# Pool engine's indirect row gathers in the edge-convolution kernel: pacing of DMA issue with filler work

A Trainium2 kernel in raw Bass, reviewed for correctness before it was run.

## The reference

~~~python
import numpy as np
import jax
import jax.numpy as jnp
def _softmax(x, axis=-1):
    return jax.nn.softmax(x, axis=axis)
def _gelu(x):
    return jax.nn.gelu(x, approximate=True)
def _silu(x):
    return jax.nn.silu(x)
def _sigmoid(x):
    return jax.nn.sigmoid(x)
def _layernorm(x, axis=-1, eps=1e-05):
    m = jnp.mean(x, axis=axis, keepdims=True)
    v = jnp.var(x, axis=axis, keepdims=True)
    return (x - m) / jnp.sqrt(v + eps)
def _scatter_add(tgt, idx, src, axis=0):
    return tgt.at[idx].add(src)
def _segment_sum(src, seg, n):
    return jax.ops.segment_sum(src, seg, n)
kernel_name = 'mk_gnn_resnorm_d1_gnn_r8_6ab0a4'
def setup_inputs(seed: int=0):
    np.random.seed(seed)
    _w = jnp.asarray
    def _rec_inputs():
        import jax
        import jax.numpy as jnp
        _gk = jax.random.key(seed)
        x = -0.0005121 + 1.001 * jax.random.normal(jax.random.fold_in(_gk, 1), (6250, 64), jnp.float32)
        src = jax.random.randint(jax.random.fold_in(_gk, 2), (200000,), 0, 6250, jnp.int32)
        dst = jax.random.randint(jax.random.fold_in(_gk, 3), (200000,), 0, 6250, jnp.int32)
        _o = jnp.argsort(dst, stable=True)
        src = src[_o]
        dst = dst[_o]
        return (x, src, dst)
    x, src, dst = _rec_inputs()
    def _L0_gnn_setup():
        import jax, jax.numpy as jnp
        import numpy as np
        N_NODES = 6250
        N_EDGES = 100000
        IN_CH = 64
        HID = 128
        OUT_CH = 64
        BN_EPS = 1e-05
        key = jax.random.key(seed)
        k = jax.random.split(key, 6)
        x = jax.random.normal(k[0], (N_NODES, IN_CH), dtype=jnp.float32)
        edge_index = jax.random.randint(k[1], (2, N_EDGES), 0, N_NODES, dtype=jnp.int64)
        gamma = jnp.ones((IN_CH,), dtype=jnp.float32)
        beta = jnp.zeros((IN_CH,), dtype=jnp.float32)
        W1 = jax.random.normal(k[2], (2 * IN_CH, HID), dtype=jnp.float32) * 0.05
        b1 = jnp.zeros((HID,), dtype=jnp.float32)
        W2 = jax.random.normal(k[3], (HID, OUT_CH), dtype=jnp.float32) * 0.05
        b2 = jnp.zeros((OUT_CH,), dtype=jnp.float32)
        return {'x': x, 'edge_index': edge_index, 'gamma': gamma, 'beta': beta, 'W1': W1, 'b1': b1, 'W2': W2, 'b2': b2}
    _L0_gnn_all = _L0_gnn_setup()
    _L0_gnn_in = {k: v for k, v in _L0_gnn_all.items() if k in ('gamma', 'beta', 'W1', 'b1', 'W2', 'b2')}
    del _L0_gnn_all
    return {'x': x, 'src': src, 'dst': dst, 'L0_gnn_gamma': _L0_gnn_in['gamma'], 'L0_gnn_beta': _L0_gnn_in['beta'], 'L0_gnn_W1': _L0_gnn_in['W1'], 'L0_gnn_b1': _L0_gnn_in['b1'], 'L0_gnn_W2': _L0_gnn_in['W2'], 'L0_gnn_b2': _L0_gnn_in['b2']}
def reference(x, src, dst, L0_gnn_gamma, L0_gnn_beta, L0_gnn_W1, L0_gnn_b1, L0_gnn_W2, L0_gnn_b2):
    import jax
    import jax.numpy as jnp
    def _L0_gnn_ref(x, edge_index, gamma, beta, W1, b1, W2, b2):
        import jax, jax.numpy as jnp
        import numpy as np
        N_NODES = 6250
        N_EDGES = 100000
        IN_CH = 64
        HID = 128
        OUT_CH = 64
        BN_EPS = 1e-05
        mean = jnp.mean(x, axis=0)
        var = jnp.mean(jnp.square(x - mean), axis=0)
        xn = (x - mean) * jax.lax.rsqrt(var + BN_EPS) * gamma + beta
        src = edge_index[0]
        dst = edge_index[1]
        xi = xn[dst]
        xj = xn[src]
        feat = jnp.concatenate([xi, xj - xi], axis=-1)
        h = jax.nn.relu(feat @ W1 + b1)
        msg = h @ W2 + b2
        agg = jax.ops.segment_max(msg, dst, num_segments=N_NODES)
        agg = jnp.where(jnp.isfinite(agg), agg, 0.0)
        return jax.nn.relu(agg)
    edge_index = jnp.stack([src, dst])
    x = _layernorm(x + _L0_gnn_ref(x, edge_index, L0_gnn_gamma, L0_gnn_beta, L0_gnn_W1, L0_gnn_b1, L0_gnn_W2, L0_gnn_b2), axis=-1)
    return x
_drawn_inputs = setup_inputs
def setup_inputs(seed=0):
    import zlib
    import numpy as np
    out = dict(_drawn_inputs(seed))
    spreads = {'L0_gnn_gamma': (1.0, 0.2),
     'L0_gnn_beta': (0.0, 0.504),
     'L0_gnn_b1': (0.0, 0.1),
     'L0_gnn_b2': (0.0, 0.1)}
    factors = {}
    for name, (base, spread) in spreads.items():
        noise = np.random.default_rng([zlib.crc32(name.encode()), seed]).standard_normal(out[name].shape)
        drawn = base * np.exp(spread * noise) if base else spread * noise
        out[name] = jnp.asarray(drawn.astype(out[name].dtype))
    for name, factor in factors.items():
        out[name] = (out[name] * factor).astype(out[name].dtype)
    return out
~~~

## The kernel before

This version passed the check below.

Parts that the change does not touch are left out, as marked.

~~~python
import concourse.bass as bass
import concourse.mybir as mybir
import numpy as np
from contextlib import ExitStack
def edge_conv_program(nc, x, src, dst, gamma, beta, W1, b1, W2, b2, out):
    f32, i32, bf16 = mybir.dt.float32, mybir.dt.int32, mybir.dt.bfloat16
    ALU, ACT, AX = mybir.AluOpType, mybir.ActivationFunctionType, mybir.AxisListType
    P = 128
    N, C = x.shape
    E = src.shape[0]
    HID = W1.shape[1]
    C1 = C + 1
    TG = 4
    GE = TG * P
    WI = 2
    WE = WI * GE
    SL = 42
    NPC = 3
    SR = SL * NPC
    WB = 7
    NI = -(-E // (2 * WE)) * WI
    NW = -(-(NI // WI) // WB) * WB
    NI = NW * WI
    S = NW * WE
    BASE = (0, E - S)
    TILES = S // P
    SB = 112
    NB = TILES // SB
    PN, TN = P, -(-N // P)
    LR = N - (PN - 1) * TN
    XG = -(-TN // TG)
    TH = -(-TN // 2)
    AG = -(-TH // TG)
    AU = 2 * AG - (TN % 2 if TH % TG == 1 else 0)
    AS = 4
    NOH = 14
    AHEAD = 5
    PICKED = 28
    REST = 8
    NX = 12
    NXB = 8
    NS = 4
    LB = NW - WB
    GROUPS = [(w, w + WB) for w in range(0, LB, WB)] + [(LB, NW - 2), (NW - 2, NW - 1), (NW - 1, NW)]
    ROWS = 64 + SL
    SCALE = -(2.0 ** 112)
    EPS = 1e-5
    FAR = 1.0e6
    GT = -(-E // P)
    ND = 6
    assert C == 64 and HID == P and S <= E < 2 * S and TILES == NB * SB and 0 < LR < TN and PN * TN <= N + SL and TN == 2 * TH - 1 and NW <= P
    assert E - S >= 1 and 2 * S - E >= GE and SB % TG == 0
    total = PICKED * TN
    picked, fill, tiles = [], [], 0
    for k in range(NI):
        if tiles == (len(picked) + 1) * TN:
            picked.append(k + 1)
        want = total * max(k - 1, 0) // (NI - REST) - tiles
        fill.append(max(0, min(want, 9, (len(picked) + 1) * TN - tiles, total - tiles)))
        tiles += fill[k]
    ahead = [min(total, max(sum(fill[0:k + 1]) + AHEAD if k else 0, min(k, 2) * NOH // 2)) for k in range(NI + 1)]
    gathered = [k for k in range(NI) if k not in picked]
    ends = {w1 * WI + 2: (n, w0 % WB, w0 % WB + w1 - w0) for n, (w0, w1) in enumerate(GROUPS)}
    LAST = NI - 3
    first_step = [0] + [k + 1 for k in picked]
    assert len(picked) == PICKED and tiles == total and picked[-1] < LAST and GROUPS[-3][1] * WI + 2 == NI - 2
    assert all(ahead[k] - NOH <= sum(fill[0:k]) for k in range(NI + 1)) and all(fill[k] == 0 for k in range(2))
    def wide_rows(k):
        return k in gathered and gathered.index(k) >= NX
    def wide_slot(i):
        return (i + NX // 2) % NXB
    taken = [k for k in range(NI) if not wide_rows(k)]
    def sides(k):
        return 1 if k == 0 else 2
    def landed(g):
        return 16 * TG * sides(gathered[g])
    def wide_landed(i):
        return 16 * TG * 2 * (i // NXB + 1)
    keys_dram = nc.dram_tensor("keys_dram", [NW, 2 * WE], bf16, kind="Internal").ap()
    reset_dram = nc.dram_tensor("reset_dram", [NW, 2 * WE], bf16, kind="Internal").ap()
    a_dram = nc.dram_tensor("a_dram", [N + SL, NPC, HID], bf16, kind="Internal").ap()
    b_dram = nc.dram_tensor("b_dram", [P * TN, HID], f32, kind="Internal").ap()
    xp_dram = nc.dram_tensor("xp_dram", [N + SL, C], f32, kind="Internal").ap()
    ctx = ExitStack()
    with ctx:
        def sb(name, shape, dt=f32):
            return ctx.enter_context(nc.sbuf_tensor(name, shape, dt))
        def pb(name, shape, dt=f32):
            return ctx.enter_context(nc.psum_tensor(name, shape, dt))
        def sem(name):
            return ctx.enter_context(nc.semaphore(name))
        ident = sb("ident", [P, P])
        ones = sb("ones", [P, P])
        eps_col = sb("eps_col", [P, 1])
        part_col = sb("part_col", [P, 1])
        upper = sb("upper", [P, 1])
        slot0 = sb("slot0", [P, 1])
        slot_row = sb("slot_row", [P, SL])
        slot_rep = sb("slot_rep", [1, SR])
        slot_key = sb("slot_key", [P, 1])
        zeros = sb("zeros", [P, NPC * HID], bf16)
        zeros_f = sb("zeros_f", [P, C])
        src_t = sb("src_t", [P, 2 * NB * P], i32)
        src_ix = sb("src_ix", [P, NB, SB, 2], i32)
        dst_r = sb("dst_r", [NW, 2, WE + 2], i32)
        win_key = sb("win_key", [NW, 2])
        win_pick = sb("win_pick", [NW, 2])
        step_t = sb("step_t", [P, 2, WE + 1])
        order_col = sb("order_col", [NW, 1])
        last_key = sb("last_key", [P, NI, TG, 2])
        first_a = sb("first_a", [1, 2, NW + 1], i32)
        first_o = sb("first_o", [1, 2, NW + 1], i32)
        first_f = sb("first_f", [1, 2, NW + 1])
        span = sb("span", [1, 2, NW])
        order = sb("order", [1, 8])
        in_order = sb("in_order", [1, 1], i32)
        tail_ix = sb("tail_ix", [P, WB], i32)
        tail_f = sb("tail_f", [P, WB])
        tail_far = sb("tail_far", [P, WB])
        xtab = sb("xtab", [P, TN, NPC, C], bf16)
        late = sb("late", [P, 2 * TH * C])
        part = sb("part", [P, C])
        part_sq = sb("part_sq", [P, C])
        w_a = sb("w_a", [P, HID])
        w_b = sb("w_b", [P, HID])
        w_ab = sb("w_ab", [P, HID])
        w_xs = sb("w_xs", [P, HID])
        w2 = sb("w2", [HID, C])
        b1c = sb("b1c", [HID, 1])
        bias1 = sb("bias1", [HID, 1])
        b2b = sb("b2b", [P, C])
        gam = sb("gam", [P, 1])
        bet = sb("bet", [P, 1])
        bn = sb("bn", [P, 6])
        oh = sb("oh", [P, NOH, 2 * GE], bf16)
        node0 = sb("node0", [P, 1])
        minus_key = sb("minus_key", [P, 1])
        xb = sb("xb", [P, NXB, TG, 2, HID])
        kb = sb("kb", [P, NS, 2 * WE], bf16)
        rb = sb("rb", [P, NS, WE], bf16)
        aw = sb("aw", [SR, NS, 2, HID], bf16)
        hid = sb("hid", [HID, 2, 2, GE])
        runmax = sb("runmax", [P, 2, GE])
        xwin = sb("xwin", [ROWS, WB, C])
        bias2 = sb("bias2", [ROWS, WB, C])
        y = sb("y", [ROWS, WB, C])
        norm = sb("norm", [ROWS, 5, WB])
        best = sb("best", [P, 1 + N])
        pair_ix = sb("pair_ix", [P, 2], i32)
        dst_row = sb("dst_row", [1, P], i32)
        col_row = sb("col_row", [1, P], i32)
        msg = sb("msg", [C1, P])
        acc = sb("acc", [P, C1])
        xblk = sb("xblk", [P, C])
        cen_sq = sb("cen_sq", [P, C])
        nrm = sb("nrm", [P, 5])
        yblk = sb("yblk", [P, C])
        src_tv = src_t[:, :].rearrange("p (h b e) -> p h b e", h=2, b=NB)
        src_b = src_t[0:PN, 0:2 * GE]
        xn = late[:, :].rearrange("p (t c) -> p t c", c=C)
        xn_v = late[:, :].rearrange("p (q a) -> p q a", q=TH)
        xf = late[0:C, 0:2 * P]
        node_key = best[0:PN, 0:GE].bitcast(bf16)
        xg = best[:, GE:3 * GE].rearrange("p (u e) -> p u e", u=2)
        onehot = best[0:SR, 3 * GE:5 * GE].bitcast(bf16).rearrange("p (u h e) -> p u h e", u=2, h=2)
        pick = best[:, 5 * GE:5 * GE + 2 * TG * 2 * SL].rearrange("p (u n s) -> p u n s", u=2, s=SL)
        xp = best[:, 7 * GE:9 * GE].rearrange("p (h e) -> p h e", h=2)
        a_st = oh[:, :, :].rearrange("p n e -> p (n e)")[:, 0:2 * AS * TG * NPC * HID]\
            .rearrange("p (s t h w c) -> p s t h w c", s=AS, t=TG, h=2, w=NPC)
        rows = best[:, 10 * GE:10 * GE + 2 * TG * 2 * C1].rearrange("p (u n c) -> p u n c", u=2, c=C1)
        xs = xb[:, :, :, :, :].rearrange("p u t h c -> p (u t h c)").rearrange("p (u t h c) -> p u t h c", t=TG, h=2, c=C)
        a_slots = oh[:, :, :].rearrange("p n e -> p (n e)").bitcast(f32)[:, 0:AS * TG * NPC * HID]\
            .rearrange("p (s e) -> p s e", s=AS)
        b_st = [xb[:, NX // 2 + g, :, :, :] for g in range(2)] + \
            [a_slots[:, g, 0:TG * 2 * HID].rearrange("p (t h c) -> p t h c", t=TG, h=2) for g in (3, 0, 1, 2)] + [xb[:, NX // 2, :, :, :]]
        pair = xs[:, 0, 0, :, :]
        down = best[0:NW, 7 * GE:7 * GE + WE + 1].bitcast(bf16).rearrange("p (h e) -> p h e", h=2)
        a_rows = a_st[:, :, :, :, :, :].rearrange("p s t h w c -> p s (t h) (w c)")
        keys = hid[0:NW, 0, :, :].rearrange("p h e -> p (h e)").bitcast(bf16).rearrange("p (h e) -> p h e", h=2)
        reset = hid[0:NW, 1, :, :].rearrange("p h e -> p (h e)").bitcast(bf16).rearrange("p (h e) -> p h e", h=2)
        step = step_t[0:NW, :, :]
        sums = step_t[:, :, :].rearrange("p h e -> p (h e)")[0:ROWS, 0:WB * C].rearrange("p (w c) -> p w c", c=C)
        res, cen = part[:, :], part_sq[:, :]
        xt = best[:, 0:TH * PN]
        xt_v = xt.rearrange("p (q e) -> p q e", e=PN)
        fold = best[:, TH * PN:TH * PN + P]
        stat = best[:, TH * PN + P:TH * PN + P + 16]
        squares = kb[:, :, :].rearrange("p s e -> p (s e)").bitcast(f32)[:, 0:TH * PN]
        src_f = rb[:, :, :].rearrange("p s e -> p (s e)").bitcast(f32)[0:SB, 0:2 * NB * P]\
            .rearrange("p (h b e) -> p h b e", h=2, b=NB)
        last_r = best[0:NW, 8 * GE:8 * GE + 2 * WE].rearrange("p (h e) -> p h e", h=2)
        ps_x = pb("ps_x", [P, GE])
        ps_h = pb("ps_h", [HID, 2, GE])
        ps_mr = pb("ps_mr", [P, GE])
        ps_acc = pb("ps_acc", [P, GE])
        ps_g = pb("ps_g", [P, 2, GE])
        ps_k = pb("ps_k", [P, GE])
        acc_v = ps_acc[0:ROWS, 0:WB * C1].rearrange("p (w c) -> p w c", c=C1)
        slots_ps = ps_acc[:, GE - SL:GE]
        slots_v = slots_ps.rearrange("p (a n) -> p a n", a=1).to_broadcast([P, TG * 2, SL])
        ps_xt = [ps_x, ps_k]
        ps_a = [ps_x, ps_mr, ps_k, ps_g[:, 1, :]]
        ps_order = ps_acc[0:1, 0:1]
        node_keys_ps = ps_k[0:PN, :].bitcast(bf16)
        ps_sum = ps_g[:, 0, 0:1]
        ps_var = ps_g[:, 0, 1:2]
        ps_bias = ps_g[:, 0, 2:3]
        ps_slot = ps_mr[0:SR, 0:1]
        ps_tail = ps_mr[0:ROWS, 0:WB + 1]
        last_keys_ps = ps_acc[:, 0:TG * NW]
        ps_src = [ps_h[:, 0, :], ps_h[:, 1, :]]
        X_PARTS = [(0, 3 * TG), (3 * TG, TH)]
        SRC_GROUPS = [(1, 3), (3, 5), (5, NB)]
        LAST_GROUPS = [(i, h) for i in range(WI) for h in range(2)]
        consts_ready, ones_ready, zeros_ready = sem("consts_ready"), sem("ones_ready"), sem("zeros_ready")
        cols_ready = sem("cols_ready")
        x_hi, x_rest, x_mid, x_lo = sem("x_hi"), sem("x_rest"), sem("x_mid"), sem("x_lo")
        src_first, src_in, dst_in = sem("src_first"), sem("src_in"), sem("dst_in")
        x_in = [sem(f"x_in{n}") for n in range(2)]
        fold_sum_ready, warm, x_pads_ready, xt_pads_ready = sem("fold_sum_ready"), sem("warm"), sem("x_pads_ready"), sem("xt_pads_ready")
        win_in, par_in = sem("win_in"), sem("par_in")
        pads_ready = sem("pads_ready")
        src_f_ready, src_ps, src_ix_ready = sem("src_f_ready"), sem("src_ps"), sem("src_ix_ready")
        xt_ps, xt_sb = sem("xt_ps"), sem("xt_sb")
        part_ready, sum_ps, mean_ready, sq_ready, var_ps = sem("part_ready"), sem("sum_ps"), sem("mean_ready"), sem("sq_ready"), sem("var_ps")
        std_in, std_ready, fold_ready, bias_ps, weights_ready = sem("std_in"), sem("std_ready"), sem("fold_ready"), sem("bias_ps"), sem("weights_ready")
        keys_ready, reset_ready, step_ready = sem("keys_ready"), sem("reset_ready"), sem("step_ready")
        last_r_ready, last_ps, last_ready = sem("last_r_ready"), sem("last_ps"), sem("last_ready")
        order_ready, order_ps, flag_ready = sem("order_ready"), sem("order_ps"), sem("flag_ready")
        slot_ps, slot_key_ready = sem("slot_ps"), sem("slot_key_ready")
        firsts_ready, tail_ps, tail_ready = sem("firsts_ready"), sem("tail_ps"), sem("tail_ready")
        a_ps, a_hi, a_rest, a_mid, a_lo = sem("a_ps"), sem("a_hi"), sem("a_rest"), sem("a_mid"), sem("a_lo")
        a_out = [sem(f"a_out{s}") for s in range(AS)]
        b_ps, b_even, b_odd, b_first, b_out = sem("b_ps"), sem("b_even"), sem("b_odd"), sem("b_first"), sem("b_out")
        keys_out, xp_out = sem("keys_out"), sem("xp_out")
        dve_step = sem("dve_step")
        rows_in = [sem(f"rows_in{u}") for u in range(NX)]
        wide_in = [sem(f"wide_in{u}") for u in range(NXB)]
        wide_ps = sem("wide_ps")
        key_in = [sem(f"key_in{s}") for s in range(NS)]
        rst_in = [sem(f"rst_in{s}") for s in range(NS)]
        aw_in = [sem(f"aw_in{s}") for s in range(NS)]
        xwin_in = sem("xwin_in")
        src_b_in, node_key_ready, node_ps = sem("src_b_in"), sem("node_key_ready"), sem("node_ps")
        oh_ready, segment_ps = sem("oh_ready"), sem("segment_ps")
        distance, onehot_ready, pick_ready = sem("distance"), sem("onehot_ready"), sem("pick_ready")
        x_ps, x_sb = sem("x_ps"), sem("x_sb")
        hid_ps, hid_sb = sem("hid_ps"), sem("hid_sb")
        msg_ps, turn_ps, run_ready = sem("msg_ps"), sem("turn_ps"), sem("run_ready")
        rows_sb = sem("rows_sb")
        acc_ps, added = sem("acc_ps"), sem("added")
        end_step, end_sq, end_std, xwin_used = sem("end_step"), sem("end_sq"), sem("end_std"), sem("xwin_used")
        y_ready, y_out, tail_out = sem("y_ready"), sem("y_out"), sem("tail_out")
        g_in, g_pair_in, g_x_ps, g_x_sb = sem("g_in"), sem("g_pair_in"), sem("g_x_ps"), sem("g_x_sb")
        g_hid_ps, g_hid_sb, g_msg_ps, g_msg = sem("g_hid_ps"), sem("g_hid_sb"), sem("g_msg_ps"), sem("g_msg")
        g_col, g_merged, g_block, g_acc_ps, g_acc_sb = sem("g_col"), sem("g_merged"), sem("g_block"), sem("g_acc_ps"), sem("g_acc_sb")
        g_step, g_sq, g_std, g_x_in, g_y, g_out = sem("g_step"), sem("g_sq"), sem("g_std"), sem("g_x_in"), sem("g_y"), sem("g_out")
        block = ctx.enter_context(nc.Block())
        def overlapped(ap, start, rows_, width, stride):
            return bass.AP(tensor=ap.tensor, offset=start, ap=[[stride, rows_], [1, width]])
        def unit_tiles(u):
            return min(TG, (TN + 1 - u % 2) // 2 - u // 2 * TG)
        def node_blocks(eng, body):
            with eng.Fori(0, N // P) as b:
                body(b, b * P)
            if N % P:
                body(N // P, N - P)
        def edge_tiles(eng, body):
            with eng.Fori(0, E // P) as i:
                body(i, i * P)
            if E % P:
                body(E // P, E - P)
        @block.sync
        def _(sp):
            for h in range(2):
                tiles = src[BASE[h]:BASE[h] + S].rearrange("(b q e) -> q b e", q=SB, e=P)
                sp.dma_start(src_tv[0:SB, h, 0, :], tiles[:, 0, :]).then_inc(src_first, 16)
            nodes = x[0:(PN - 1) * TN, :].rearrange("(p t) c -> p t c", t=TN)
            rest = x[(PN - 1) * TN:N, :].rearrange("(p t) c -> p t c", p=1)
            for n, (q0, q1) in enumerate(X_PARTS):
                t0, t1 = 2 * q0, min(2 * q1, TN)
                if n == 1:
                    sp.wait_ge(x_pads_ready, 2)
# ... lines 284 to 309 left out
            sp.dma_start(xp_dram[N:N + SL, :], zeros_f[0:SL, :]).then_inc(xp_out, 16)
            sp.wait_ge(src_f_ready, 2)
            load_src(0)
            def load_keys(w):
                s = w % NS
                sp.dma_start(kb[0:SR, s, :], keys_dram[w:w + 1, :].to_broadcast([SR, 2 * WE])).then_inc(key_in[s], 16)
            def load_resets(w):
                s = w % NS
                pair = bass.AP(tensor=reset_dram.tensor, offset=w * 2 * WE, ap=[[WE, 2], [0, C], [1, WE]])
                sp.dma_start(rb[:, s, :], pair).then_inc(rst_in[s], 16)
            table = a_dram[0:PN * TN, :, :].rearrange("(p t) w c -> p t (w c)", t=TN)
            for g in range(AG):
                t0, t1 = 2 * g * TG, min(TN, 2 * g * TG + 2 * TG)
                sp.wait_ge(a_lo, min(2 * g + 2, AU))
                for p0, p1 in ((0, 112), (112, PN)):
                    sp.dma_start(table[p0:p1, t0:t1, :], a_rows[p0:p1, g % AS, 0:t1 - t0, :])\
                        .then_inc(a_out[g % AS], 16)
                if g == 4:
                    sp.wait_ge(keys_out, 48)
                    sp.wait_ge(sq_ready, 1)
                    load_keys(0)
                    sp.wait_ge(src_ix_ready, 5)
                    load_resets(0)
            b_table = b_dram.rearrange("(p t) c -> p t c", t=TN)
            for g in range(AG):
                t0, t1 = 2 * g * TG, min(TN, 2 * g * TG + 2 * TG)
                sp.wait_ge(b_even, g + 1)
                sp.wait_ge(b_odd, min(g + 1, AU - AG))
                for p0, p1 in ((0, 112), (112, PN)):
                    sp.dma_start(b_table[p0:p1, t0:t1, :], b_st[g][p0:p1, :, :, :].rearrange("p t h c -> p (t h) c")[:, 0:t1 - t0, :])\
                        .then_inc(b_first if g == 0 else b_out, 16)
            sp.wait_ge(flag_ready, 1)
            windowed = sp.value_load(in_order[0:1, 0:1], min_val=0, max_val=1)
            def starts(ap, last):
                _, firsts = nc.values_load_multi_w_load_instructions(
                    ap, engines=[mybir.EngineType.SP], min_val=0, max_val=last,
                    skip_runtime_bounds_check_because="in_order is set only where every start lies in 0..last")
                return firsts
            def load_table(w):
                s = w % NS
                firsts = starts(first_a[0:1, :, w], N)
                for h in range(2):
                    sp.dma_start(aw[:, s, h, :], a_dram[bass.ds(firsts[h], SL), :, :].rearrange("n w c -> (n w) c")).then_inc(aw_in[s], 16)
            def load_window(w):
                load_keys(w)
                load_table(w)
                load_resets(w)
            def load_nodes(b):
                if b > 0:
                    sp.wait_ge(xwin_used, b)
                for h in range(2):
                    firsts = starts(first_o[0:1, h, b * WB:(b + 1) * WB], N)
                    for p in range(WB):
                        sp.dma_start(xwin[h * 64:h * 64 + SL, p, :], xp_dram[bass.ds(firsts[p], SL), :]).then_inc(xwin_in, 16)
            def store_nodes(b):
                sp.wait_ge(y_ready, b + 1)
                for w in range(b * WB, (b + 1) * WB):
                    if w > 0:
                        sp.wait_ge(y_out, 32 * w)
                    firsts = starts(first_o[0:1, :, w], N - SL)
                    for h in range(2):
                        sp.dma_start(out[bass.ds(firsts[h], SL), :], y[h * 64:h * 64 + SL, w % WB, :]).then_inc(y_out, 16)
            with sp.If(windowed == 1):
                sp.wait_ge(weights_ready, 2)
                for s in range(AS):
                    sp.wait_ge(a_out[s], 32 * len(range(s, AG, AS)))
                load_table(0)
                for w in range(1, NS):
                    load_window(w)
                load_src(1)
                xw = 96 * (N // 96)
                sp.dma_start(xp_dram[0:xw, :].rearrange("(p t) c -> p (t c)", p=96),
                             x[0:xw, :].rearrange("(p t) c -> p (t c)", p=96)).then_inc(xp_out, 16)
                sp.dma_start(xp_dram[xw:N, :], x[xw:N, :]).then_inc(xp_out, 16)
                sp.wait_ge(xp_out, 48)
                load_nodes(0)
                segment = 2
                for w in range(NW):
                    sp.wait_ge(run_ready, (w + 1) * WI)
                    if w + NS < NW:
                        load_window(w + NS)
                    if segment < PICKED and (w + 1) * WI > first_step[segment - 1] - 5:
                        load_src(segment)
                        segment += 1
                    if w >= WB and w % WB == 1:
                        load_nodes(w // WB)
                    if w >= WB and w % WB == 2:
                        store_nodes(w // WB - 1)
                sp.wait_ge(y_out, 32 * LB)
                sp.wait_ge(tail_out, 16 * WB)
            with sp.Else():
                sp.wait_ge(xp_out, 16)
                sp.wait_ge(b_first, 32)
                sp.wait_ge(b_out, 32 * (AG - 1))
                sp.wait_ge(key_in[0], 16)
                sp.wait_ge(rst_in[0], 16)
                for s in range(AS):
                    sp.wait_ge(a_out[s], 32 * len(range(s, AG, AS)))
                def node_block(b, first):
                    sp.wait_ge(g_step, b * 6 + 2)
                    sp.dma_start(xblk[:, :], x[bass.ds(first, P), :]).then_inc(g_x_in, 16)
                    sp.wait_ge(g_y, b + 1)
                    sp.dma_start(out[bass.ds(first, P), :], yblk[:, :]).then_inc(g_out, 16)
                node_blocks(sp, node_block)
                sp.wait_ge(g_out, 16 + 16 * -(-N // P))
        @block.gpsimd
        def _(pool):
            pool.memset(ident[:, :], 0.0).then_inc(consts_ready, 1)
            pool.wait_ge(consts_ready, 1)
            pool.affine_select(out=ident[:, :], in_=ident[:, :], compare_op=ALU.not_equal, fill=1.0, base=0,
                               pattern=[[-1, P]], channel_multiplier=1).then_inc(consts_ready, 1)
            pool.iota(slot_row[:, :], pattern=[[1, SL]], base=1, channel_multiplier=0,
                      allow_small_or_imprecise_dtypes=True).then_inc(consts_ready, 1)
            pool.iota(slot_rep[:, :], pattern=[[1, SL], [0, NPC]], base=1, channel_multiplier=0,
                      allow_small_or_imprecise_dtypes=True).then_inc(consts_ready, 1)
            pool.iota(part_col[:, :], pattern=[[0, 1]], base=0, channel_multiplier=1,
                      allow_small_or_imprecise_dtypes=True).then_inc(consts_ready, 1)
            def gather(g):
                k = gathered[g]
                b, q = divmod(k * TG, SB)
                for t in range(TG):
                    for h in range(sides(k)):
                        pool.indirect_dma_start(xs[:, g, t, h, :], None, x[:, :],
                                                bass.IndirectOffsetOnAxis(ap=src_ix[:, b, q + t, h:h + 1], axis=0))\
                            .then_inc(rows_in[g], 16)
            def gather_wide(i):
                k = gathered[NX + i]
                u = wide_slot(i)
                if i == 0:
                    pool.wait_ge(b_first, 32)
                    pool.wait_ge(b_out, 32 * (AG - 1))
                if i >= NXB:
                    pool.wait_ge(wide_ps, i - NXB + 1)
                elif i >= NXB - NX // 2:
                    pool.wait_ge(x_ps, 2 * u + 2)
                b, q = divmod(k * TG, SB)
                for t in range(TG):
                    for h in range(2):
                        pool.indirect_dma_start(xb[:, u, t, h, :], None, b_dram[:, :],
                                                bass.IndirectOffsetOnAxis(ap=src_ix[:, b, q + t, h:h + 1], axis=0))\
                            .then_inc(wide_in[u], 16)
            pool.wait_ge(src_ix_ready, 2)
            for g in range(NX):
                gather(g)
            pool.wait_ge(flag_ready, 1)
            windowed = pool.value_load(in_order[0:1, 0:1], min_val=0, max_val=1)
            with pool.If(windowed == 1):
                pool.wait_ge(src_ix_ready, 5)
                for i in range(len(gathered) - NX):
                    gather_wide(i)
                def scatter(p):
                    pool.indirect_dma_start(out[:, :], bass.IndirectOffsetOnAxis(ap=tail_ix[0:ROWS, p:p + 1], axis=0),
                                            y[:, p, :], None, bounds_check=N - 1, oob_is_err=False).then_inc(tail_out, 16)
                pool.wait_ge(tail_ready, 1)
                pool.wait_ge(y_ready, LB // WB + 1)
                pool.wait_ge(y_out, 32 * LB)
                for p in range(WB - 2):
                    scatter(p)
                for p in range(WB - 2, WB):
                    pool.wait_ge(y_ready, len(GROUPS) - WB + p + 1)
                    scatter(p)
            with pool.Else():
                for u in range(NX):
                    pool.wait_ge(rows_in[u], landed(u))
                def edge_tile(i, first):
                    loaded = pool.to_reg(i * 48 + 48)
                    pool.wait_ge(src_ix_ready, 2)
                    pool.wait_ge(g_in, loaded)
                    for side in range(2):
                        pool.indirect_dma_start(pair[:, side, :], None, x[:, :],
                                                bass.IndirectOffsetOnAxis(ap=pair_ix[:, side:side + 1], axis=0)).then_inc(g_pair_in, 16)
                edge_tiles(pool, edge_tile)
        @block.scalar
        def _(act):
            act.wait_ge(pads_ready, 3)
            act.dma_start(first_a[:, 0, :], bass.AP(tensor=dst.tensor, offset=0, ap=[[0, 1], [WE, NW + 1], [1, 1]]),
                          allow_slow_non_contiguous=True).then_inc(win_in, 16)
            act.dma_start(first_a[:, 1, 0:NW], bass.AP(tensor=dst.tensor, offset=E - S, ap=[[0, 1], [WE, NW], [1, 1]]),
                          allow_slow_non_contiguous=True).then_inc(win_in, 16)
            for h in range(2):
                act.dma_start(w_b[h * C:(h + 1) * C, :], W1[C:2 * C, :]).then_inc(par_in, 16)
                act.dma_start(gam[h * C:(h + 1) * C, :], gamma.rearrange("(c a) -> c a", a=1)).then_inc(par_in, 16)
                act.dma_start(bet[h * C:(h + 1) * C, :], beta.rearrange("(c a) -> c a", a=1)).then_inc(par_in, 16)
                act.dma_start(w_a[h * C:(h + 1) * C, :], W1[0:C, :]).then_inc(par_in, 16)
            act.dma_start(w2[:, :], W2).then_inc(par_in, 16)
            act.dma_start(b1c[:, :], b1.rearrange("(c a) -> c a", a=1)).then_inc(par_in, 16)
            act.dma_start(b2b[:, :], b2.rearrange("(a c) -> a c", a=1).to_broadcast([P, C])).then_inc(par_in, 16)
            act.sem_inc(g_out, 16)
            act.sem_inc(g_acc_sb, 1)
            act.sem_inc(g_step, 6)
            act.wait_ge(ones_ready, 2)
            act.activation(bn[:, 2:3], eps_col[:, :], ACT.Sqrt).then_inc(warm, 1)
            for g in range(AG):
                q0, q1 = g * TG, min(TH, g * TG + TG)
                act.wait_ge(xt_ps, g + 1)
                act.activation(xt[:, q0 * PN:q1 * PN], ps_xt[g % 2][:, 0:(q1 - q0) * PN], ACT.Copy, accum_out=stat[:, g:g + 1])\
                    .then_inc(xt_sb, 1)
            act.wait_ge(mean_ready, 1)
            act.wait_ge(xt_pads_ready, 4)
            act.activation(squares, xt, ACT.Square, bias=stat[:, AG + 1:AG + 2], accum_out=stat[:, AG + 2:AG + 3]).then_inc(sq_ready, 1)
            def x_hi_piece(g):
                t0, t1 = g * TG, min(TN, g * TG + TG)
                act.activation(xtab[0:PN, t0:t1, 0, :], xn[0:PN, t0:t1, :], ACT.Copy).then_inc(x_hi, 1)
            for g in range(4):
                x_hi_piece(g)
            act.wait_ge(warm, 1)
            act.wait_ge(std_in, 1)
            act.activation(bn[:, 2:3], bn[:, 1:2], ACT.Sqrt).then_inc(std_ready, 1)
            def split_hi(u):
                n = unit_tiles(u)
                act.wait_ge(a_ps, u // 2 + 1)
                if u >= 2 * AS and u % 2 == 0:
                    act.wait_ge(a_out[u // 2 % AS], 32 * (u // (2 * AS)))
                act.activation(a_st[0:PN, u // 2 % AS, 0:n, u % 2, 0, :],
                               ps_a[u % 4][0:PN, 0:n * HID].rearrange("p (t c) -> p t c", c=HID), ACT.Copy).then_inc(a_hi, 1)
            def split_mid(u):
                n = unit_tiles(u)
                act.wait_ge(a_rest, u + 1)
                act.activation(a_st[0:PN, u // 2 % AS, 0:n, u % 2, 1, :],
                               ps_a[u % 4][0:PN, 0:n * HID].rearrange("p (t c) -> p t c", c=HID), ACT.Copy).then_inc(a_mid, 1)
            act.wait_ge(step_ready, 1)
            act.activation(down[:, :, :], step[:, :, :], ACT.Relu, scale=-1.0, accum_out=order_col[:, :]).then_inc(order_ready, 1)
            split_hi(0)
            for u in range(AU):
                if u + 1 < AU:
                    split_hi(u + 1)
                split_mid(u)
            for g in range(AG):
                n = min(TG, TH - g * TG)
                act.wait_ge(b_ps, g + 1)
                if g >= 2:
                    act.wait_ge(a_out[(AG + g - 2) % AS], 32 * len(range((AG + g - 2) % AS, AG, AS)))
                if g == AG - 1:
                    act.wait_ge(b_first, 32)
                act.activation(b_st[g][0:PN, 0:n, 0, :], ps_a[2 * (AG + g) % 4][0:PN, 0:n * HID].rearrange("p (t c) -> p t c", c=HID),
                               ACT.Copy).then_inc(b_even, 1)
            last_v = last_key[:, :, :, :].rearrange("p (w i) t h -> p t w i h", i=WI)
            def last_piece(n, i, h):
                act.wait_ge(last_ps, n + 1)
                act.activation(last_v[:, :, :, i, h], last_keys_ps.rearrange("p (t w) -> p t w", w=NW), ACT.Copy).then_inc(last_ready, 1)
            def node_keys(m):
                act.wait_ge(src_b_in, 32 * m + 32)
                if m > 0:
                    act.wait_ge(node_ps, m)
                act.activation(node_key, src_b, ACT.Identity, bias=node0[0:PN, :]).then_inc(node_key_ready, 1)
            def window_onehot(k):
                w, i = divmod(k, WI)
                s = w % NS
                if i == 0:
                    act.wait_ge(key_in[s], 16 * (w // NS + 1))
                act.activation(onehot[:, k % 2, :, :],
                               kb[0:SR, s, :].rearrange("p (h e) -> p h e", h=2)[:, :, i * GE:(i + 1) * GE],
                               ACT.Abs, bias=minus_key[0:SR, :]).then_inc(distance, 1)
                act.wait_ge(distance, k + 1)
                act.activation(onehot[:, k % 2, :, :], onehot[:, k % 2, :, :], ACT.Relu, bias=ones[0:SR, 0:1],
                               scale=-1.0).then_inc(onehot_ready, 1)
            act.wait_ge(cols_ready, 2)
            act.wait_ge(keys_out, 48)
            act.wait_ge(b_ps, AG)
            window_onehot(0)
            node_keys(0)
            for g in range(4, XG):
                x_hi_piece(g)
            act.wait_ge(weights_ready, 2)
            act.wait_ge(flag_ready, 1)
            windowed = act.value_load(in_order[0:1, 0:1], min_val=0, max_val=1)
            with act.If(windowed == 1):
# ... lines 577 to 1179 left out
_INS = ["x", "src", "dst", "L0_gnn_gamma", "L0_gnn_beta", "L0_gnn_W1", "L0_gnn_b1", "L0_gnn_W2", "L0_gnn_b2"]
def kernel(**inputs):
# ... lines 1182 to 1185 left out
    for name in _INS:
        a = np.ascontiguousarray(inputs[name])
        arrays[f"in_{name}"] = a
        args.append(nc.dram_tensor(f"in_{name}", a.shape, mybir.dt.from_np(a.dtype), kind="ExternalInput").ap())
    out = nc.dram_tensor("out_0", inputs["x"].shape, mybir.dt.float32, kind="ExternalOutput").ap()
# ... lines 1191 to 1194 left out
~~~

## The change

The change spaces out the indirect row gathers that the Pool engine issues, so that their descriptors reach the shared DMA queues at a steadier pace and the key, reset and table loads from the SP queue can get in between. After every `indirect_dma_start` in `gather` and `gather_wide`, the Pool engine clears a private scratch tensor `spacer` of `SPACE = 384` fp32 columns, which takes up a fixed short time. No other instruction uses `spacer`, so the data flow and all semaphore counts stay as they were.

~~~diff
--- before.py
+++ after.py
@@ -47,8 +47,9 @@
     EPS = 1e-5
     FAR = 1.0e6
     GT = -(-E // P)
     ND = 6
+    SPACE = 384
     assert C == 64 and HID == P and S <= E < 2 * S and TILES == NB * SB and 0 < LR < TN and PN * TN <= N + SL and TN == 2 * TH - 1 and NW <= P
     assert E - S >= 1 and 2 * S - E >= GE and SB % TG == 0
     total = PICKED * TN
     picked, fill, tiles = [], [], 0
@@ -154,8 +155,9 @@
         xblk = sb("xblk", [P, C])
         cen_sq = sb("cen_sq", [P, C])
         nrm = sb("nrm", [P, 5])
         yblk = sb("yblk", [P, C])
+        spacer = sb("spacer", [P, SPACE])
         src_tv = src_t[:, :].rearrange("p (h b e) -> p h b e", h=2, b=NB)
         src_b = src_t[0:PN, 0:2 * GE]
         xn = late[:, :].rearrange("p (t c) -> p t c", c=C)
         xn_v = late[:, :].rearrange("p (q a) -> p q a", q=TH)
@@ -431,8 +433,9 @@
                     for h in range(sides(k)):
                         pool.indirect_dma_start(xs[:, g, t, h, :], None, x[:, :],
                                                 bass.IndirectOffsetOnAxis(ap=src_ix[:, b, q + t, h:h + 1], axis=0))\
                             .then_inc(rows_in[g], 16)
+                        pool.memset(spacer[:, :], 0.0)
             def gather_wide(i):
                 k = gathered[NX + i]
                 u = wide_slot(i)
                 if i == 0:
@@ -447,8 +450,9 @@
                     for h in range(2):
                         pool.indirect_dma_start(xb[:, u, t, h, :], None, b_dram[:, :],
                                                 bass.IndirectOffsetOnAxis(ap=src_ix[:, b, q + t, h:h + 1], axis=0))\
                             .then_inc(wide_in[u], 16)
+                        pool.memset(spacer[:, :], 0.0)
             pool.wait_ge(src_ix_ready, 2)
             for g in range(NX):
                 gather(g)
             pool.wait_ge(flag_ready, 1)
~~~

## The check

The check is the build for the chip, then a run in the instruction-level simulator with its race detector on. The run must end, and the outputs must be finite and agree with the reference within bounds. The ways it can end:

A. it passes
B. a data race: two accesses to the same memory (SBUF, PSUM or DRAM) that nothing orders, a PSUM bank conflict among them
C. a semaphore race: a wait that different increments can meet, or an increment or clear that is not ordered with a wait and can change what the wait sees
D. deadlock or hang: instructions wait on each other for ever, whether the build finds the cycle, the simulator stops, or the run times out
E. NaN or inf turns up in an output or on the way
F. wrong values: finite, but they differ from the reference by more than the check allows
G. a read of memory that was never written or still holds another tile's data, or an access out of bounds
H. the build refuses the kernel: no space, an operand or instruction that the hardware rules do not allow, or a check of the builder such as low-precision accumulation
I. the chip stops the program with an error

## The review, before the run

**Semaphore counts.** The new `pool.memset(spacer[:, :], 0.0)` has no `then_inc`. It follows the complete `indirect_dma_start(...).then_inc(rows_in[g], 16)` statement, and likewise the one for `wide_in[u]`, so both increments stay on the DMAs. `landed(g)` is still 16 × 4 × sides and `wide_landed(i)` still 128 per use of a slot. Safe.

**Deadlock.** A memset waits on nothing, and the order of the Pool waits on `src_ix_ready`, `b_first`, `b_out`, `wide_ps`, `x_ps` and `flag_ready` is unchanged. The gathers only issue later. In `Else`, Pool still waits on `rows_in[u]` for the first twelve gathers. Safe.

**Gather buffers.** `xs` and `xb` slots are guarded by the same waits, placed before the loop over t and h. A later issue cannot overtake a reader that those waits already order. `spacer` is a separate `sb(...)` allocation and aliases none of the views over `best`, `oh`, `xb`, `hid`, `kb` or `rb`.

**SBUF space.** With N = 6250, NW = 98, NI = 196, NB = 7 and TN = 49, the large tensors per partition are:
- `xb` 32768, `oh` 28672, `best` 25004, `xtab` 18816, `kb` 16384, `late` 12800 bytes.
- `dst_r` 8208, `step_t` 8200, `rb` and `hid` 8192 each, `src_t` 7168, `src_ix` and `last_key` 6272 each.

With everything else, the old total is 210360 bytes, about 211008 if each tensor is padded to 32 bytes. `spacer` adds 1536, giving about 212544. The Trainium skill's SBUF page puts the usable space at about 208 KiB, which is 212992 bytes. It fits with roughly 450 bytes to spare. A few small builder constants would still fit, but a coarser padding would not. This is a real but small risk.

**Operand rules.** An fp32 memset of [128, 384] in SBUF on Pool is ordinary, and the kernel already does one on `ident`. No PSUM is touched. The port that Pool shares with the Vector engine affects time only.

**Numerics and uninitialised reads.** Nothing reads `spacer`, so no value can change.

**Write against write on `spacer`.** This is the place that deserves the least trust. Group 0 has one side, so `gather` issues 4 + 11 × 8 = 92 memsets. `gather_wide` runs for 196 − 28 − 12 = 156 groups and issues 1248 more.

All 1340 write the same 1536 bytes on all partitions. None increments a semaphore, so no wait anywhere can observe that one has completed. The instruction between two memsets is an indirect DMA start on the same queue, which does not wait for the memset. The Pool waits between groups concern DMA, PE and other producers, never a memset.

Only program order on one engine remains. The skill's GPSIMD page says that the completion of a Pool instruction gates whatever waits on its semaphore and does not hold back the next Pool instruction. Each core does serve its own partitions in order, and every write stores zero, so the chip's result would be harmless. A detector that orders accesses by semaphores still sees two unordered writes.

The old code shows how same-engine repeats are handled. `act.activation(bn[:, 2:3], eps_col[:, :], ACT.Sqrt).then_inc(warm, 1)` writes a column that ACT later writes again. ACT itself executes `act.wait_ge(warm, 1)` just before that second write. In the shown code that wait serves only a write after a write on one engine.

The Pool code likewise has `pool.wait_ge(consts_ready, 1)` between the `memset` of `ident` and the `affine_select` over it, though that pair also reads. The memsets on `spacer` have no such guard. The first pair is already exposed: the memsets after t = 0 and t = 1 of `gather(0)`.

What could save the version is a detector that exempts same-engine writes as in-order. No shown line relies on such an exemption for Pool.

Chances: A 28%, B 62%, C 1%, D 1%, E 0.5%, F 1%, G 0.5%, H 5%, I 1%.
Forecast: B

## The result

The version failed with a data race.

~~~text
RaceCondition: Single-core race (core 0)
WRITE(spacer) without proper synchronization with prior op WRITE(spacer) which is Pool instruction #12, but this WRITE is only synchronized with Pool instructions through #7.
Prior Instruction I-4933 :  PL Memset out=[dt.float32@spacer_set:[[384, 128], [1, 384]]] mode=Const constant=0 
Current Instruction I-4937 :  PL Memset out=[dt.float32@spacer_set:[[384, 128], [1, 384]]] mode=Const constant=0 
~~~

## The repair

A later version passed the same check. Against the failing version:

~~~diff
--- before.py
+++ after.py
@@ -42,19 +42,18 @@
     NS = 4
     LB = NW - WB
     GROUPS = [(w, w + WB) for w in range(0, LB, WB)] + [(LB, NW - 2), (NW - 2, NW - 1), (NW - 1, NW)]
     ROWS = 64 + SL
     SCALE = -(2.0 ** 112)
     EPS = 1e-5
     FAR = 1.0e6
     GT = -(-E // P)
     ND = 6
-    SPACE = 384
     assert C == 64 and HID == P and S <= E < 2 * S and TILES == NB * SB and 0 < LR < TN and PN * TN <= N + SL and TN == 2 * TH - 1 and NW <= P
     assert E - S >= 1 and 2 * S - E >= GE and SB % TG == 0
     total = PICKED * TN
     picked, fill, tiles = [], [], 0
     for k in range(NI):
         if tiles == (len(picked) + 1) * TN:
             picked.append(k + 1)
         want = total * max(k - 1, 0) // (NI - REST) - tiles
         fill.append(max(0, min(want, 9, (len(picked) + 1) * TN - tiles, total - tiles)))
@@ -150,19 +149,19 @@
         pair_ix = sb("pair_ix", [P, 2], i32)
         dst_row = sb("dst_row", [1, P], i32)
         col_row = sb("col_row", [1, P], i32)
         msg = sb("msg", [C1, P])
         acc = sb("acc", [P, C1])
         xblk = sb("xblk", [P, C])
         cen_sq = sb("cen_sq", [P, C])
         nrm = sb("nrm", [P, 5])
         yblk = sb("yblk", [P, C])
-        spacer = sb("spacer", [P, SPACE])
+        spacer = sb("spacer", [P, 1])
         src_tv = src_t[:, :].rearrange("p (h b e) -> p h b e", h=2, b=NB)
         src_b = src_t[0:PN, 0:2 * GE]
         xn = late[:, :].rearrange("p (t c) -> p t c", c=C)
         xn_v = late[:, :].rearrange("p (q a) -> p q a", q=TH)
         xf = late[0:C, 0:2 * P]
         node_key = best[0:PN, 0:GE].bitcast(bf16)
         xg = best[:, GE:3 * GE].rearrange("p (u e) -> p u e", u=2)
         onehot = best[0:SR, 3 * GE:5 * GE].bitcast(bf16).rearrange("p (u h e) -> p u h e", u=2, h=2)
         pick = best[:, 5 * GE:5 * GE + 2 * TG * 2 * SL].rearrange("p (u n s) -> p u n s", u=2, s=SL)
@@ -247,18 +246,19 @@
         oh_ready, segment_ps = sem("oh_ready"), sem("segment_ps")
         distance, onehot_ready, pick_ready = sem("distance"), sem("onehot_ready"), sem("pick_ready")
         x_ps, x_sb = sem("x_ps"), sem("x_sb")
         hid_ps, hid_sb = sem("hid_ps"), sem("hid_sb")
         msg_ps, turn_ps, run_ready = sem("msg_ps"), sem("turn_ps"), sem("run_ready")
         rows_sb = sem("rows_sb")
         acc_ps, added = sem("acc_ps"), sem("added")
         end_step, end_sq, end_std, xwin_used = sem("end_step"), sem("end_sq"), sem("end_std"), sem("xwin_used")
         y_ready, y_out, tail_out = sem("y_ready"), sem("y_out"), sem("tail_out")
+        spaced = sem("spaced")
         g_in, g_pair_in, g_x_ps, g_x_sb = sem("g_in"), sem("g_pair_in"), sem("g_x_ps"), sem("g_x_sb")
         g_hid_ps, g_hid_sb, g_msg_ps, g_msg = sem("g_hid_ps"), sem("g_hid_sb"), sem("g_msg_ps"), sem("g_msg")
         g_col, g_merged, g_block, g_acc_ps, g_acc_sb = sem("g_col"), sem("g_merged"), sem("g_block"), sem("g_acc_ps"), sem("g_acc_sb")
         g_step, g_sq, g_std, g_x_in, g_y, g_out = sem("g_step"), sem("g_sq"), sem("g_std"), sem("g_x_in"), sem("g_y"), sem("g_out")
         block = ctx.enter_context(nc.Block())
         def overlapped(ap, start, rows_, width, stride):
             return bass.AP(tensor=ap.tensor, offset=start, ap=[[stride, rows_], [1, width]])
         def unit_tiles(u):
             return min(TG, (TN + 1 - u % 2) // 2 - u // 2 * TG)
@@ -420,44 +420,49 @@
             pool.wait_ge(consts_ready, 1)
             pool.affine_select(out=ident[:, :], in_=ident[:, :], compare_op=ALU.not_equal, fill=1.0, base=0,
                                pattern=[[-1, P]], channel_multiplier=1).then_inc(consts_ready, 1)
             pool.iota(slot_row[:, :], pattern=[[1, SL]], base=1, channel_multiplier=0,
                       allow_small_or_imprecise_dtypes=True).then_inc(consts_ready, 1)
             pool.iota(slot_rep[:, :], pattern=[[1, SL], [0, NPC]], base=1, channel_multiplier=0,
                       allow_small_or_imprecise_dtypes=True).then_inc(consts_ready, 1)
             pool.iota(part_col[:, :], pattern=[[0, 1]], base=0, channel_multiplier=1,
                       allow_small_or_imprecise_dtypes=True).then_inc(consts_ready, 1)
+            handshakes = [0]
+            def space():
+                pool.memset(spacer[:, :], 0.0).then_inc(spaced, 1)
+                handshakes[0] += 1
+                pool.wait_ge(spaced, handshakes[0])
             def gather(g):
                 k = gathered[g]
                 b, q = divmod(k * TG, SB)
                 for t in range(TG):
                     for h in range(sides(k)):
                         pool.indirect_dma_start(xs[:, g, t, h, :], None, x[:, :],
                                                 bass.IndirectOffsetOnAxis(ap=src_ix[:, b, q + t, h:h + 1], axis=0))\
                             .then_inc(rows_in[g], 16)
-                        pool.memset(spacer[:, :], 0.0)
+                        space()
             def gather_wide(i):
                 k = gathered[NX + i]
                 u = wide_slot(i)
                 if i == 0:
                     pool.wait_ge(b_first, 32)
                     pool.wait_ge(b_out, 32 * (AG - 1))
                 if i >= NXB:
                     pool.wait_ge(wide_ps, i - NXB + 1)
                 elif i >= NXB - NX // 2:
                     pool.wait_ge(x_ps, 2 * u + 2)
                 b, q = divmod(k * TG, SB)
                 for t in range(TG):
                     for h in range(2):
                         pool.indirect_dma_start(xb[:, u, t, h, :], None, b_dram[:, :],
                                                 bass.IndirectOffsetOnAxis(ap=src_ix[:, b, q + t, h:h + 1], axis=0))\
                             .then_inc(wide_in[u], 16)
-                        pool.memset(spacer[:, :], 0.0)
+                        space()
             pool.wait_ge(src_ix_ready, 2)
             for g in range(NX):
                 gather(g)
             pool.wait_ge(flag_ready, 1)
             windowed = pool.value_load(in_order[0:1, 0:1], min_val=0, max_val=1)
             with pool.If(windowed == 1):
                 pool.wait_ge(src_ix_ready, 5)
                 for i in range(len(gathered) - NX):
                     gather_wide(i)
~~~

## Which parts matter

Each of these was run through the same check:

- only the part of the repair at lines 159 to 159 (from `spacer = sb("spacer", [P, SPACE])`) of the failing version: failed with a data race, as before
- only the part of the repair at lines 256 to 256 (from `g_in, g_pair_in, g_x_ps, g_x_sb = sem("g_in"), sem("g_pair_in"), sem("`) of the failing version: failed with a data race, as before
- the repair without its part at lines 51 to 51 (from `SPACE = 384`) of the failing version: passed the check
- the repair without its part at lines 437 to 437 (from `pool.memset(spacer[:, :], 0.0)`) of the failing version: failed with a data race, as before
- the repair without its part at lines 454 to 454 (from `pool.memset(spacer[:, :], 0.0)`) of the failing version: failed with a data race, as before

## Why

**Fault.** Two added lines cause it, both reading `pool.memset(spacer[:, :], 0.0)`, one in `gather` and one in `gather_wide`. Every execution writes the whole of `spacer`. None carries a `then_inc`, so no wait can show that an earlier memset has finished.

The loops are Python loops, so the memsets are unrolled:
- `gather` issues 4 for group 0, because `sides(0)` is 1, and 8 for each of the other eleven groups, 92 in all.
- `gather_wide` adds 156 × 8 = 1248 in the windowed branch.

Between two neighbours in one group the source has only an `indirect_dma_start` on the same queue, which increments `rows_in[g]` or `wide_in[u]` and waits for no memset. The waits between groups of `gather_wide` concern other producers.

**The message.** As the message reads, the detector credits an instruction with the earlier work it has been synchronized with. It says the current write "is only synchronized with Pool instructions through #7", while the prior write is "Pool instruction #12". Both are `PL Memset` with the same pattern `[[384, 128], [1, 384]]` on `spacer_set`, so they overlap completely. Being on one engine in program order did not count as an order between them.

**The repair.** The helper `space()` replaces both memsets. It issues the memset with `.then_inc(spaced, 1)`, raises the Python counter `handshakes[0]`, and runs `pool.wait_ge(spaced, handshakes[0])`. The n-th memset brings `spaced` to n, and Pool waits for n before it issues anything further, so memset n + 1 always follows a completed memset n. The counter runs through both functions, so the last memset of `gather` is ordered before the first of `gather_wide` too. This is a real completion order, so it is a cure and not a way of silencing the check.

**What the runs of parts decide.**
- Both call sites are needed. The repair without its part at line 437 fails with a data race, and so does the repair without its part at line 454.
- Resizing `spacer` to `[P, 1]` alone still fails. A smaller target is still overwritten by every memset.
- Declaring `spaced` alone still fails. It is only what the helper needs.
- Removing `SPACE = 384` does not matter. The repair without that part passes.

The full repair with `spacer` left at 384 columns is not run. The handshake does not depend on the size, so it should order that one as well. The resize seems to belong to the pacing: the delay now comes from the wait for completion rather than from a long memset.

**Not settled.** The output does not tie I-4933 and I-4937 to particular trips, nor say which wait gives "through #7". It also does not show whether either version improves the pace of the DMA queues.

## On a chip

Probably only the checker objects. The Trainium skill's GPSIMD page says that each Pool core serves its own partitions of every instruction and starts the next one after finishing its share of the last, so these identical memsets should land in order core by core. By the code, every write stores zero and nothing shown reads `spacer`, so even another order would leave the same bytes; no chip run is shown.

## The review in hindsight

The review was right, in cause and in letter. The deciding step was to ask of a tensor nobody reads what orders its writers: "None increments a semaphore, so no wait anywhere can observe that one has completed."

It then tested the obvious defence, program order on one engine, against the kernel's own habits. It found `act.wait_ge(warm, 1)` before ACT's second write of `bn[:, 2:3]`, and `pool.wait_ge(consts_ready, 1)` between the memset and the `affine_select` on `ident`, a pair that also reads. That evidence made an exemption for writes on one engine unlikely and moved the forecast away from a pass.

It also kept the chip apart from the check, calling the chip's result harmless while still forecasting a race. The close SBUF budget it worked out turned out not to matter: the run got as far as the simulator's race detector.

## What to carry to other kernels

When filler or pacing instructions are added on the Pool engine, treat their scratch target like any other buffer: under this check each repeated write needs a predecessor that a wait or an explicit drain shows completed, even on one engine and even if nothing reads the result. Check that a wait that shows each such write completed, or an explicit drain, stands before the next write of the same bytes. Cover every call site, since fixing one of two left the race here; shrinking the target did not help.
